# A change to a kernel

A Trainium2 kernel in raw Bass. Each change is traced through the code before it is run; then its result is given, and at the end why.

## The inputs

The reference program's inputs, by name, type and shape:

~~~text
x: float32 [8, 128, 256]
ctx_2048: float32 [8, 128, 256]
L0_xattn_Wh: float32 [2, 128, 128]
L0_xattn_wg_w: float32 [256, 256]
L0_xattn_wo_w: float32 [256, 256]
L0_xattn_gn_gamma: float32 [256]
L0_xattn_gn_beta: float32 [256]
L0_ffn_weight: float32 [256, 256]
L1_xattn_ln_w: float32 [256]
L1_xattn_ln_b: float32 [256]
L1_xattn_wq: float32 [2048, 256]
L1_xattn_wq_scale: float32 []
L1_xattn_q_in_scale: float32 [256]
L1_xattn_wqx: float32 [2048, 256]
L1_xattn_wqx_scale: float32 []
L1_xattn_qx_in_scale: float32 [256]
L1_xattn_wk: float32 [1024, 256]
L1_xattn_wk_scale: float32 []
L1_xattn_k_in_scale: float32 [256]
L1_xattn_wv: float32 [1024, 256]
L1_xattn_wv_scale: float32 []
L1_xattn_v_in_scale: float32 [256]
L1_xattn_w_kv_x: float32 [2048, 256]
L1_xattn_qln_w: float32 [128]
L1_xattn_qln_b: float32 [128]
L1_xattn_kln_w: float32 [128]
L1_xattn_kln_b: float32 [128]
L1_xattn_qxln_w: float32 [128]
L1_xattn_qxln_b: float32 [128]
L1_xattn_kxln_w: float32 [128]
L1_xattn_kxln_b: float32 [128]
L1_xattn_wproj: float32 [256, 4096]
L1_xattn_proj_w_scale: float32 []
L1_xattn_proj_in_scale: float32 []
L1_xattn_proj_smooth: float32 [4096]
L1_ffn_gate_w: float32 [16, 256]
L1_ffn_w1: bfloat16 [16, 176, 256]
L1_ffn_w2: bfloat16 [16, 256, 176]
L1_ffn_w3: bfloat16 [16, 176, 256]
L1_ffn_sw1: bfloat16 [352, 256]
L1_ffn_sw2: bfloat16 [256, 352]
L1_ffn_sw3: bfloat16 [352, 256]
~~~

## The kernel

This version passes the check below. Parts that the changes do not touch are left out, as marked.

~~~python
from contextlib import ExitStack
import concourse.bass as bass
from concourse import mybir
P = 128
F32 = mybir.dt.float32
F32R = mybir.dt.float32r
BF16 = mybir.dt.bfloat16
I16 = mybir.dt.int16
I32 = mybir.dt.int32
ALU = mybir.AluOpType
ACT = mybir.ActivationFunctionType
AX = mybir.AxisListType.X
FP8_MAX = 448.0
FP8_MIN_NORMAL = 2.0 ** -6
MAGIC_F32 = 1.5 * 2.0 ** 20
MAGIC_BF16 = 1.5 * 2.0 ** 4
SEMAPHORES = """
x_loaded ctx_loaded l0w_loaded ffnw_loaded ident_zero consts_ready gn_loaded ln_loaded out_stored
# ... lines 19 to 32 stand in the diff
    NB, S, D = x.shape
    KB = D // P
    H = Wh.shape[0]
    T = NB * S
    NCH = w_all.shape[1] // 512
# ... lines 38 to 40 left out
    CB = wprojT.shape[0] // P
# ... lines 42 to 45 left out
    assert S == P and D == 256 and H == KB and CB == 32
    with ExitStack() as ctx:
        sem = {n: ctx.enter_context(nc.semaphore(n)) for n in SEMAPHORES}
        def sb(name, shape, dt=F32, where=ctx):
            return where.enter_context(nc.sbuf_tensor(name, shape, dt))
        x_tok = sb("x_tok", [P, NB, D])
        ident = sb("ident", [P, P])
        nhalf = sb("nhalf", [P, 8])
        small = sb("small", [P, 512])
        with ExitStack() as a:
# ... lines 56 to 80 stand in the diff
            qkT = sb("qkT", [P, 2, 6, P], where=a)
            prob = sb("prob", [P, 2, 4, P], where=a)
            pTs = sb("pTs", [P, 4, P], where=a)
            yb = sb("yb", [P, 512], BF16, a)
            ym = sb("ym", [P, 512], BF16, a)
            zq = sb("zq", [P, 2, 4, P], BF16, a)
            xn1 = sb("xn1", [P, D], where=a)
            lnT = sb("lnT", [P, KB, P], where=a)
# ... lines 89 to 91 left out
            ctile = sb("ctile", [P, KB, P], where=a)
        with ExitStack() as m:
# ... lines 94 to 106 left out
        bank = [ctx.enter_context(nc.psum_tensor(f"bank{i}", [P, 512], F32)) for i in range(8)]
# ... lines 108 to 119 left out
        mv = cols(48, NB, 2)
        rstd = cols(64, NB)
        amax = cols(72, 16)
        amr = cols(88, 16)
        am4 = cols(104, 16)
# ... lines 125 to 129 left out
        insc = cols(404, KB, 4)
        wsc = cols(140, 4)
        wrow = cols(144, KB, 4)
        rsin = cols(152, 4, KB)
        lnwb = cols(412, 2, KB)
        qlnt = cols(416, 4, 2)
        smt = cols(424, CB)
        rsm = cols(204, CB)
        pjs = cols(236, 2)
        pjp = cols(238, 1)
        wmean = cols(240, 2, 8)
# ... lines 141 to 149 left out
        var8 = cols(330, NB)
# ... lines 151 to 157 left out
        wmean2 = cols(364, 2, 8)
        wkm = cols(380, KB, 16)
        stage_loaded = [sem["stage0_loaded"], sem["stage1_loaded"], sem["stage2_loaded"], sem["stage3_loaded"]]
        experts_loaded = [sem["experts0_loaded"], sem["experts1_loaded"], sem["experts2_loaded"]]
        def after(e, s, n):
            if not isinstance(n, int) or n > 0:
                e.wait_ge(s, n)
        def bc(ap, shape):
# ... lines 166 to 171 stand in the diff
        @block.sync
        def _(sp):
            sp.dma_start(x_tok[:], x.rearrange("b s d -> s b d")).then_inc(sem["x_loaded"], 16)
            sp.dma_start(ctx_all[:], ctxT.rearrange("(k p) t -> p k t", p=P)).then_inc(sem["ctx_loaded"], 16)
            sp.dma_start(wl0[:, 0, :, 0:P], Wh.rearrange("h d e -> d h e")).then_inc(sem["l0w_loaded"], 16)
            sp.dma_start(wl0[:, 1], wg.rearrange("(k p) n -> p k n", p=P)).then_inc(sem["l0w_loaded"], 16)
            sp.dma_start(wl0[:, 2], wo.rearrange("(k p) n -> p k n", p=P)).then_inc(sem["l0w_loaded"], 16)
            sp.dma_start(decay[:], decayT.rearrange("h t s -> t h s")).then_inc(sem["l0w_loaded"], 16)
            sp.dma_start(gb[:, 0], gamma.rearrange("(a n) -> a n", a=1).to_broadcast([P, D])).then_inc(sem["gn_loaded"], 16)
            sp.dma_start(gb[:, 1], beta.rearrange("(a n) -> a n", a=1).to_broadcast([P, D])).then_inc(sem["gn_loaded"], 16)
            sp.dma_start(ffw[:].rearrange("p (k o) q -> p k (o q)", k=KB),
                         ffn_wT.rearrange("(k p) n -> p k n", p=P)).then_inc(sem["ffnw_loaded"], 16)
            sp.dma_start(vectors, channel_vectors).then_inc(sem["ln_loaded"], 16)
            sp.dma_start(wsc, w_scales.rearrange("(a v) -> a v", a=1).to_broadcast([P, 4])).then_inc(sem["ln_loaded"], 16)
            sp.dma_start(pjs, proj_scales.rearrange("(a v) -> a v", a=1).to_broadcast([P, 2])).then_inc(sem["ln_loaded"], 16)
            w_v = w_all.rearrange("(k p) (c n) -> p c k n", p=P, n=512)
# ... lines 188 to 203 stand in the diff
                sp.wait_ge(sem["kv_mm"], b * UN)
                sp.dma_start(ctile[:], c_v[:, :, bass.ds(b * P, P)]).then_inc(sem["ctile_loaded"], 16)
            with sp.Fori(0, NB) as b:
                sp.wait_ge(sem["out_ready"], b + 1)
                sp.dma_start(out.rearrange("b s d -> s b d")[:, bass.ds(b, 1), :], x_tok[:, bass.ds(b, 1), :]).then_inc(sem["out_stored"], 16)
            sp.wait_ge(sem["out_stored"], 16 * NB)
        @block.gpsimd
        def _(pool):
# ... lines 212 to 216 left out
            pool.wait_ge(sem["consts_ready"], 2)
            def power(dst, src, n, ready, count, done):
                pool.wait_ge(ready, count)
                pool.tensor_tensor(dst, src, nhalf[:, 0:n], ALU.pow).then_inc(done, 1)
# ... lines 221 to 234 stand in the diff
                power(nrs[:, 1:2], nvr[:, 1:2], 1, sem["n2_var"], nb1, sem["n2_rstd"])
            def input_y(b1, versions):
                pool.wait_ge(sem["lnT_saved"], KB * b1)
                after(pool, sem["xq_cross_done"], b1 - 1)
                for v in versions:
                    pool.tensor_tensor(n_yb[:, v].rearrange("p (k t) -> p k t", k=KB), lnT[:],
                                       rsin[:, v].unsqueeze(2).to_broadcast([P, KB, P]), ALU.mult).then_inc(sem["n_y"], 1)
            def finish_xq_self(b1):
                pool.wait_ge(sem["n_sum"], b1)
                after(pool, sem["kv_mm"], (b1 - 1) * UN - 1)
                for v in (0, 2, 3):
                    pool.tensor_tensor(xq[:, v].rearrange("p k t -> p (k t)"), n_yb[:, v], n_mg[:, v], ALU.subtract)\
                        .then_inc(sem["xq_self_done"], 1)
            def finish_xq_cross(b1):
                after(pool, sem["kv_mm"], (b1 - 1) * UN)
# ... lines 250 to 259 left out
                                   ALU.mult).then_inc(sem["p_done"], 1)
# ... lines 261 to 283 left out
            pool.wait_ge(sem["kv_mm"], NB * UN)
            pool.dma_start(gw[:], gate_wT.rearrange("(k p) e -> p k e", p=P)).then_inc(sem["g_loaded"], 16)
# ... lines 286 to 294 left out
            power(mrs, mvr, 1, sem["m_var"], 1, sem["m_rstd"])
            with pool.Fori(1, NB) as b:
                power(mrs, mvr, 1, sem["m_var"], b + 1, sem["m_rstd"])
        @block.tensor
        def _(pe):
# ... lines 300 to 318 left out
            for b in range(NB):
                pe.wait_ge(sem["xn_done"], b + 1)
                after(pe, sem["xnT_saved"], b - 1)
                transposed_pair(bank[b % 2], xn[:, b]).then_inc(sem["xnT_mm"], 1)
            pe.wait_ge(sem["kt_saved"], 4)
            for j in range(4):
                half, h = j // 2, j % 2
                pe.wait_ge(sem["xnT_saved"], 4 * half + 4)
                after(pe, sem["qt_saved"], j - 1)
                pe.matmul(bank[2 + j % 2][:, :], wl0[:, 0, h, 0:P], xnT[:, h, half * 512:(half + 1) * 512],
                          start=True, stop=True).then_inc(sem["qt_mm"], 1)
            pe.wait_ge(sem["qt_saved"], 4)
            for h in range(H):
                for b in range(NB):
# ... lines 333 to 338 stand in the diff
                half, h = j // 2, j % 2
# ... lines 340 to 351 stand in the diff
                    after(pe, sem["wyT_saved"], b - 1)
                    transposed_pair(bank[b % 2], xn[:, b]).then_inc(sem["wyT_mm"], 1)
                if b >= 1:
                    c = b - 1
                    pe.wait_ge(sem["wyT_saved"], c + 1)
                    if c >= 2:
                        pe.wait_ge(sem["x1_done"], c - 1)
                    else:
                        pe.wait_ge(sem["o_saved"], 4)
                    for k in range(KB):
                        mm = pe.matmul(bank[4 + c % 2][:, 0:D], xnT[:, k, c * P:(c + 1) * P], wl0[:, 2, k],
                                       start=(k == 0), stop=(k == KB - 1))
# ... lines 364 to 372 stand in the diff
                    c = b - 1
                    pe.wait_ge(sem["xdT_saved"], c + 1)
                    after(pe, sem["f_bf"], c - 1)
                    for k in range(KB):
                        mm = pe.matmul(bank[2 + c % 2][:, 0:D], xnT[:, k, c * P:(c + 1) * P],
                                       ffw[:, 2 * k:2 * k + 2], start=(k == 0), stop=(k == KB - 1))
                    mm.then_inc(sem["f_mm"], 1)
            pe.wait_ge(sem["w_lo"], NCH)
            pe.wait_ge(sem["kvx_done"], KB)
            pe.wait_ge(sem["pj_l"], CB // 4)
            pe.wait_ge(sem["f_bf"], NB)
            pe.wait_ge(sem["xdT_saved"], NB)
            def norm_transpose(b1):
                pe.wait_ge(sem["n2_norm"], b1)
                after(pe, sem["lnT_saved"], KB * (b1 - 1))
                for k in range(KB):
                    mm = pe.transpose(pTk[:, 256 + k * P:256 + (k + 1) * P], xn1[:, k * P:(k + 1) * P], ident[:])
                mm.then_inc(sem["lnT_mm"], 1)
            def project(n, s, b):
                g, cross = s // 2, s % 2
                if s == 0:
                    pe.wait_ge(sem["xq_self_done"], 3 * b + 1)
                if s == 1:
                    pe.wait_ge(sem["xq_cross_done"], b + 1)
                after(pe, sem["qn_done"], n)
                ver = 1 if cross else 0
# ... lines 399 to 401 left out
                mm.then_inc(sem["q_mm"], 1)
                if s == 0:
                    pe.wait_ge(sem["xq_self_done"], 3 * b + 3)
                after(pe, sem["kn_done"], n)
                after(pe, sem["v_saved"], n)
                if s == 1:
                    pe.wait_ge(sem["ctile_loaded"], (b + 1) * 16)
# ... lines 409 to 418 left out
                mm.then_inc(sem["kv_mm"], 1)
            def transpose_qk(n, s):
                pe.wait_ge(sem["qn_done"], n + 1)
                pe.wait_ge(sem["kn_done"], n + 1)
                after(pe, sem["kT_saved"], n)
# ... lines 424 to 426 left out
                mm.then_inc(sem["t_mm"], 1)
            def scores(n, s):
                pe.wait_ge(sem["kT_saved"], n + 1)
                after(pe, sem["exp_done"], n)
                for h in range(4):
                    mm = pe.matmul(pS[:, h * P:(h + 1) * P], qkT[:, s % 2, h], qkT[:, s % 2, 4 + h // 2], start=True, stop=True)
                mm.then_inc(sem["s_mm"], 1)
            def transpose_p(n, s):
                pe.wait_ge(sem["p_done"], n + 1)
                after(pe, sem["pT_saved"], n)
                for h in range(4):
                    mm = pe.transpose(pPT[:, h * P:(h + 1) * P], prob[:, s % 2, h], ident[:])
                mm.then_inc(sem["pt_mm"], 1)
            def values(n, s):
                pe.wait_ge(sem["pT_saved"], n + 1)
                pe.wait_ge(sem["v_saved"], n + 1)
                after(pe, sem["y_out"], n)
# ... lines 444 to 446 left out
                mm.then_inc(sem["o_mm2"], 1)
            def out_proj(n, s, b):
                pe.wait_ge(sem["z_done"], n + 1)
                if s == 0:
                    after(pe, sem["x3_done"], b)
# ... lines 452 to 457 left out
                mm.then_inc(sem["r_mm"], 1)
# ... lines 459 to 474 left out
                    pe.wait_ge(sem["lnT_saved"], KB * (b + 2))
# ... lines 476 to 478 left out
            pe.wait_ge(sem["lnT_saved"], KB)
# ... lines 480 to 486 left out
            pe.wait_ge(sem["x3_done"], NB)
            pe.wait_ge(sem["g_loaded"], 16)
            pa, pb2, ph, pacc, pmix = bank[0:2], bank[2:4], bank[4:6], bank[6], bank[7]
            def gate_and_transpose(b):
                pe.wait_ge(sem["m_norm"], b + 1)
                after(pe, sem["g_exp"], b)
                for k in range(KB):
                    mm = pe.transpose(pmix[:, k * P:(k + 1) * P], mn[:, k * P:(k + 1) * P], ident[:])
                mm.then_inc(sem["mT_mm"], 1)
                pe.wait_ge(sem["mT_saved"], b + 1)
                for k in range(KB):
                    mm = pe.matmul(pmix[:, 256:256 + NE], mT[:, k], gw[:, k], start=(k == 0), stop=(k == KB - 1))
                mm.then_inc(sem["g_mm"], 1)
            def up(n, p, b):
                if p == 0:
                    pe.wait_ge(sem["mT_lo"], b + 1)
                    pe.wait_ge(sem["mT_hi"], b + 1)
# ... lines 504 to 506 left out
                for ab, o, done in ((0, pa, sem["up_a"]), (1, pb2, sem["up_b"])):
# ... lines 508 to 518 left out
                mm.then_inc(sem["hT_mm"], 1)
# ... lines 520 to 529 left out
                mm.then_inc(sem["down_mm"], 1)
# ... lines 531 to 552 left out
        def _(act):
            copy = nc.scalar.activation
            for j in range(4):
                h, half = j // 2, j % 2
                act.wait_ge(sem["kt_mm"], j + 1)
                copy(KT[:, h, half * 512:(half + 1) * 512], bank[2 + j % 2][:, :], ACT.Copy).then_inc(sem["kt_saved"], 1)
            for j in range(4):
# ... lines 560 to 609 stand in the diff
                for k in range(KB):
                    copy(lnT[:, k], pTk[:, 256 + k * P:256 + (k + 1) * P], ACT.Identity,
                         scale=lnwb[:, 0, k:k + 1], bias=lnwb[:, 1, k:k + 1]).then_inc(sem["lnT_saved"], 1)
            def squares(n, s):
                after(act, sem["ssq_k"], n)
                act.wait_ge(sem["q_mm"], n + 1)
                copy(sq[:, 0:4], pQ[:, :].rearrange("p (h n) -> p h n", n=P), ACT.Square).then_inc(sem["sq_q"], 1)
                act.wait_ge(sem["kv_mm"], n + 1)
                copy(sq[:, 4:6], pKV[:, 0:256].rearrange("p (h n) -> p h n", n=P), ACT.Square).then_inc(sem["sq_k"], 1)
            def save_v(n, s):
                after(act, sem["o_mm2"], n - 3)
                copy(vv[:, s % 4], pKV[:, 256:512], ACT.Copy).then_inc(sem["v_saved"], 1)
            def save_qkT(n, s):
                act.wait_ge(sem["t_mm"], n + 1)
                after(act, sem["s_mm"], n - 1)
                v = 2 * (s % 2)
                copy(qkT[:, s % 2, 0:4], pTq[:, :].rearrange("p (h n) -> p h n", n=P), ACT.Identity,
                     scale=qlnt[:, v, 0:1], bias=qlnt[:, v, 1:2])
                copy(qkT[:, s % 2, 4:6], pTk[:, 0:256].rearrange("p (h n) -> p h n", n=P), ACT.Identity,
                     scale=qlnt[:, v + 1, 0:1], bias=qlnt[:, v + 1, 1:2]).then_inc(sem["kT_saved"], 1)
            def exps(n, s):
                act.wait_ge(sem["negmax_done"], n + 1)
                after(act, sem["pt_mm"], n - 1)
# ... lines 633 to 635 left out
                mm.then_inc(sem["exp_done"], 1)
            def save_pT(n, s):
                act.wait_ge(sem["pt_mm"], n + 1)
                after(act, sem["o_mm2"], n)
                copy(pTs[:], pPT[:, :].rearrange("p (h n) -> p h n", n=P), ACT.Copy).then_inc(sem["pT_saved"], 1)
# ... lines 641 to 663 left out
            act.wait_ge(sem["x3_done"], NB)
            def m_prepare(b):
                act.wait_ge(sem["mT_mm"], b + 1)
                after(act, sem["g_mm"], b)
                after(act, sem["mT_lo"], b)
                copy(mT[:], pmix[:, 0:256].rearrange("p (k t) -> p k t", k=KB), ACT.Copy).then_inc(sem["mT_saved"], 1)
                act.wait_ge(sem["g_mm"], b + 1)
                after(act, sem["g_sig"], b)
                copy(gt[:, 0, 0:NE], pmix[:, 256:256 + NE], ACT.Exp, scale=-1.0).then_inc(sem["g_exp"], 1)
            def split_x(b):
                act.wait_ge(sem["mT_saved"], b + 1)
                after(act, sem["up_b"], b * PAIRS)
                copy(mTh[:], mT[:], ACT.Copy).then_inc(sem["mT_hi"], 1)
            def silu(n, p):
                back = {0: 1, 1: 3}.get(p, 2)
                act.wait_ge(sem["up_a"], n + 1)
# ... lines 680 to 683 left out
                act.wait_ge(sem["hT_mm"], n + 1)
                after(act, sem["down_mm"], n - back + 1)
# ... lines 686 to 706 left out
        def _(dve):
            V = nc.vector
            def done(ins, s, n):
                ins.then_inc(s, 1)
# ... lines 711 to 817 stand in the diff
                carry_wait()
                done(V.bn_aggr(nmv[:, 0], nst[:, 0]), sem["n_stats"], 2 * b1)
                V.tensor_scalar(nvr[:, 0:1], nmv[:, 0, 1:2], 1e-5, None, ALU.add).then_inc(sem["n_var"], 1)
            def normalise_x2(b, b1):
                dve.wait_ge(sem["n_rstd"], b1)
                after(dve, sem["lnT_mm"], b1 - 1)
                done(V.tensor_scalar(xn1[:], tile_of(b), nmv[:, 0, 0:1], nrs[:, 0:1], ALU.subtract, ALU.mult), sem["n_norm"], b1)
                done(V.bn_stats(nst[:, 1], xn1[:]), sem["n2_stats"], 2 * b1 - 1)
                carry_wait()
                done(V.bn_aggr(nmv[:, 1], nst[:, 1]), sem["n2_stats"], 2 * b1)
                V.tensor_scalar(nvr[:, 1:2], nmv[:, 1, 1:2], 1e-5, None, ALU.add).then_inc(sem["n2_var"], 1)
            def normalise_x3(b1):
                dve.wait_ge(sem["n2_rstd"], b1)
                V.tensor_scalar(xn1[:], xn1[:], nmv[:, 1, 0:1], nrs[:, 1:2], ALU.subtract, ALU.mult).then_inc(sem["n2_norm"], 1)
            def quantise_x(b1):
                dve.wait_ge(sem["n_y"], 4 * b1)
# ... lines 834 to 836 left out
                V.tensor_tensor(n_yb[:], n_yb[:], n_mg[:], ALU.add).then_inc(sem["n_sum"], 1)
            def variances(n, s):
                dve.wait_ge(sem["sq_q"], n + 1)
# ... lines 840 to 846 left out
                after(dve, sem["t_mm"], n)
                r = rst[:, s % 2]
                V.tensor_tensor(qn[:, 0:4], pQ[:, :].rearrange("p (h n) -> p h n", n=P),
                                r[:, 0:4].unsqueeze(2).to_broadcast([P, 4, P]), ALU.mult).then_inc(sem["qn_done"], 1)
                dve.wait_ge(sem["rstd_k"], n + 1)
                dve.wait_ge(sem["v_saved"], n + 1)
                V.tensor_tensor(qn[:, 4:6], pKV[:, 0:256].rearrange("p (h n) -> p h n", n=P),
                                r[:, 4:6].unsqueeze(2).to_broadcast([P, 2, P]), ALU.mult).then_inc(sem["kn_done"], 1)
            def row_max(n, s):
                dve.wait_ge(sem["s_mm"], n + 1)
                done(V.tensor_reduce(mxs[:, s % 2], pS[:, :].rearrange("p (h n) -> p h n", n=P), AX, ALU.max), sem["max_done"], n + 1)
                V.tensor_scalar(nmx[:, s % 2], mxs[:, s % 2], -SCALE, None, ALU.mult).then_inc(sem["negmax_done"], 1)
            def invert_sum(n, s):
                dve.wait_ge(sem["exp_done"], n + 1)
# ... lines 861 to 863 left out
                dve.wait_ge(sem["o_mm2"], n + 1)
                V.tensor_tensor(yb[:].rearrange("p (h n) -> p h n", n=P), pO[:, :].rearrange("p (h n) -> p h n", n=P),
                                rsm[:, c0:c0 + 4].unsqueeze(2).to_broadcast([P, 4, P]), ALU.mult).then_inc(sem["y_out"], 1)
            def finish_quantise(n, s):
                y, z = yb[:], zq[:, s % 2].rearrange("p j t -> p (j t)")
                dve.wait_ge(sem["y_out"], n + 1)
# ... lines 870 to 873 left out
                after(dve, sem["r_mm"], n - 1)
                V.tensor_tensor(z, y, ym[:], ALU.subtract).then_inc(sem["z_done"], 1)
# ... lines 876 to 1000 left out
def kernel(**inputs):
# ... lines 1002 to 1007 left out
    NB, S, D = x.shape
    H = g["L0_xattn_Wh"].shape[0]
# ... lines 1010 to 1012 left out
    decay = np.where(expo[None] <= 0, gam[:, None, None] ** expo[None], np.float32(0.0)).astype(np.float32)
    decay = (decay / np.sqrt(decay.sum(axis=-1))[:, None, :]).astype(np.float32)
# ... lines 1015 to 1049 left out
~~~

## The check

Each version is built for the chip and then run in the instruction-level simulator with its race detector on. The run must end, and the outputs must be finite and agree with the reference within bounds. A version can fail by a data race, a semaphore race, a deadlock, NaN or inf, wrong values, a read of memory that it has not written, or a refusal by the build. The simulator fills memory that was never written with NaN and refuses most reads of bytes that still belong to an earlier tile. The race detector takes semaphore waits and drains, with what follows from them, as order. Queue order serves between TensorE's matmuls and transposes, except in the row-tile case below; on another engine it does not order a compute instruction's write after an earlier compute instruction's read, whatever the distance. It also counts as data races, when nothing orders them, two engines on one PSUM bank and 32-partition quadrant, reads included; two matmuls from different row tiles of one tiling mode into one bank and quadrant; and two Pool instructions in which different Q7 cores both read or both write the same 16 partitions, the cores being counted from each operand's start partition. A wait on an engine's compute instruction covers its earlier compute instructions. Most reads of SBUF or PSUM bytes last written under another tensor's name are refused, padding included.

## Change 1, to the kernel above

~~~diff
--- before.py
+++ after.py
@@ -19,14 +19,14 @@
 a_stats a_var a_rstd xn_done kt_mm kt_saved v_mm v_saved0 xnT_mm xnT_saved qt_mm qt_saved at_mm
 at_tmp at_done o_mm o_saved o_stats o_var o_rstd w_mm wy_done wyT_mm wyT_saved l0_mm x1_done f_stats
 f_var f_rstd xd_done xdT_mm xdT_saved f_mm f_bf x2_done w_amax w_all wd_done stage0_loaded
-stage1_loaded stage2_loaded stage3_loaded w_mean w_mscaled w_centred w_hi w_lo tab_done kvx_loaded
-kvx_mean kvx_scaled kvx_done pj_h pj_r pj_m pj_l n_stats n_var n_rstd n_norm n2_stats n2_var n2_rstd
-n2_norm lnT_mm lnT_saved n_y ctile_loaded q_mm kv_mm t_mm s_mm pt_mm o_mm2 r_mm sq_q v_saved exp_done
-pT_saved qn_done kn_done kT_saved max_done negmax_done p_done y_out z_done x3_done g_loaded m_stats
-m_var m_rstd m_norm mT_mm mT_saved mT_hi mT_lo g_mm g_exp g_one g_sig g_dw up_a up_b hT_mm down_mm
+stage1_loaded stage2_loaded stage3_loaded w_mean w_centred w_hi w_lo tab_done kvx_loaded kvx_mean
+kvx_done pj_h pj_r pj_m pj_l n_stats n_var n_rstd n_norm n2_stats n2_var n2_rstd n2_norm lnT_mm
+lnT_saved n_y ctile_loaded q_mm kv_mm t_mm s_mm pt_mm o_mm2 r_mm sq_q v_saved exp_done pT_saved
+qn_done kn_done kT_saved max_done negmax_done p_done y_out z_done x3_done g_loaded m_stats m_var
+m_rstd m_norm mT_mm mT_saved mT_hi mT_lo g_mm g_exp g_one g_sig g_dw up_a up_b hT_mm down_mm
 silu_done h_done hT_hi hT_lo out_ready g_step n_step wd_step xd_step y_step y_step0 rinv_done var_q
 rstd_q var_k rstd_k ssq_k sq_k ssq_q experts0_loaded experts1_loaded experts2_loaded xq_cross_done
-n_sum xq_self_done
+n_sum xq_self_done w_scaled amr_ready xs_done xr_done w_sum y_done amax_step kvx_sum
 """.split()
 def build(nc, x, ctxT, Wh, wg, wo, gamma, beta, decayT, ffn_wT, channel_vectors, w_all, w_scales,
           w_kvxT, wprojT, proj_scales, gate_wT, w13T, w2T, out):
@@ -56,25 +56,24 @@
             w_hi = sb("w_hi", [P, NCH, KB, 512], F32R, a)
             w_lo = sb("w_lo", [P, NCH, KB, 512], F32R, a)
             with ExitStack() as l0:
-                xn = sb("xn", [P, NB, D], where=l0)
-                xnT = sb("xnT", [P, KB, T], where=l0)
                 ctx_all = sb("ctx_all", [P, KB, T], where=l0)
                 QT = sb("QT", [P, H, T], where=l0)
                 KT = sb("KT", [P, H, T], where=l0)
                 V0 = sb("V0", [P, H, NB, P], where=l0)
+                decay = sb("decay", [P, H, P], where=l0)
+                AT = sb("AT", [P, 2, H, P], where=l0)
+                sb("rest_of_wpj", [P, 3328], where=l0)
                 O0 = sb("O0", [P, NB, H, P], where=l0)
                 wl0 = sb("wl0", [P, 3, KB, D], where=l0)
                 gb = sb("gb", [P, 2, D], where=l0)
-                decay = sb("decay", [P, H, P], where=l0)
-                AT = sb("AT", [P, 2, H, P], where=l0)
+                stage = sb("stage", [P, 4, 1024], where=l0)
+                xn = sb("xn", [P, NB, D], where=l0)
+                xnT = sb("xnT", [P, KB, T], where=l0)
                 ffw = sb("ffw", [P, 4, P], where=l0)
                 ffm = sb("ffm", [P, 4, P], where=l0)
                 fbf = sb("fbf", [P, 2, D], BF16, where=l0)
+            wpj = sb("wpj", [P, 3, CB, D], BF16, a)
             wkvx = sb("wkvx", [P, KB, 2048], where=a)
-            wpj = sb("wpj", [P, 3, CB, D], BF16, a)
-            with ExitStack() as st:
-                sb("beyond_l0", [P, 2304], where=st)
-                stage = sb("stage", [P, 4, 1024], where=st)
             qn = sb("qn", [P, 6, P], where=a)
             sq = sb("sq", [P, 6, P], where=a)
             vv = sb("vv", [P, 4, 256], where=a)
@@ -166,6 +165,8 @@
             return ap.to_broadcast(shape)
         def tile_of(b):
             return x_tok[:].rearrange("p b d -> p (b d)")[:, bass.ds(b * D, D)]
+        def W_of(b):
+            return bank[(2, 3, 7, 6)[b // 2]][:, (b % 2) * D:(b % 2 + 1) * D]
         def quantised_row(t):
             return t.unsqueeze(2).to_broadcast([P, t.shape[1], P])
         block = ctx.enter_context(nc.Block())
@@ -188,16 +189,18 @@
             for c in range(NCH):
                 after(sp, sem["w_lo"], c - 3)
                 sp.dma_start(stage[:, c % 4].rearrange("p (k n) -> p k n", k=KB), w_v[:, c]).then_inc(stage_loaded[c % 4], 16)
-            sp.wait_ge(sem["x2_done"], NB)
-            sp.dma_start(wkvx[:], w_kvxT.rearrange("(k p) n -> p k n", p=P)).then_inc(sem["kvx_loaded"], 16)
             pj_v = wprojT.rearrange("(g c p) n -> p g c n", p=P, c=4)
             for g in range(CB // 4):
                 if g < 4:
                     sp.wait_ge(sem["w_lo"], NCH - 3 + g)
                 else:
                     sp.wait_ge(sem["pj_l"], g - 3)
+                if g == 4:
+                    sp.wait_ge(sem["l0_mm"], NB)
+                    sp.wait_ge(sem["wy_done"], NB)
+                    sp.dma_start(wkvx[:], w_kvxT.rearrange("(k p) n -> p k n", p=P)).then_inc(sem["kvx_loaded"], 16)
                 sp.dma_start(stage[:, g % 4].rearrange("p (c n) -> p c n", c=4), pj_v[:, g]).then_inc(stage_loaded[g % 4], 16)
-            sp.wait_ge(sem["pj_l"], CB // 4)
+            sp.wait_ge(sem["x2_done"], NB)
             c_v = ctxT.rearrange("(k p) t -> p k t", p=P)
             sp.dma_start(ctile[:], c_v[:, :, 0:P]).then_inc(sem["ctile_loaded"], 16)
             with sp.Fori(1, NB) as b:
@@ -221,14 +224,52 @@
             power(rstd, var8, NB, sem["a_var"], 1, sem["a_rstd"])
             pool.wait_ge(sem["w_amax"], 1)
             pool.partition_all_reduce(wmx, wmax, P, bass.bass_isa.ReduceOp.max).then_inc(sem["w_all"], 1)
-            power(rstd, var8, NB, sem["o_var"], 1, sem["o_rstd"])
-            power(rstd, var8, NB, sem["f_var"], 1, sem["f_rstd"])
-            for c in range(NCH - 2):
-                pool.wait_ge(stage_loaded[c % 4], 16 * (c // 4 + 1))
-                pool.wait_ge(sem["w_mscaled"], c + 1)
+            def centre(c):
+                pool.wait_ge(sem["w_mean"], c + 1)
                 v = stage[:, c % 4].rearrange("p (h n) -> p h n", n=P)
                 pool.tensor_tensor(v, v, wmean2[:, c % 2].unsqueeze(2).to_broadcast([P, 8, P]),
                                    ALU.subtract).then_inc(sem["w_centred"], 1)
+            def rest(c):
+                pool.wait_ge(sem["w_hi"], c + 1)
+                pool.tensor_tensor(w_lo[:, c].rearrange("p k n -> p (k n)"), stage[:, c % 4],
+                                   w_hi[:, c].rearrange("p k n -> p (k n)").bitcast(F32), ALU.subtract).then_inc(sem["w_lo"], 1)
+            def proj_rest(g):
+                src = stage[:, g % 4].rearrange("p (c n) -> p c n", c=4)
+                pool.wait_ge(sem["pj_h"], g + 1)
+                pool.tensor_tensor(src, src, wpj[:, 0, 4 * g:4 * g + 4], ALU.subtract).then_inc(sem["pj_r"], 1)
+            def proj_last(g):
+                src = stage[:, g % 4].rearrange("p (c n) -> p c n", c=4)
+                pool.wait_ge(sem["pj_m"], g + 1)
+                pool.tensor_tensor(wpj[:, 2, 4 * g:4 * g + 4], src, wpj[:, 1, 4 * g:4 * g + 4], ALU.subtract).then_inc(sem["pj_l"], 1)
+            def half_power(h):
+                a = slice(NB // 2 * h, NB // 2 * (h + 1))
+                power(rstd[:, a], var8[:, a], NB // 2, sem["o_var"], h + 1, sem["o_rstd"])
+            def pair_power(q):
+                a = slice(2 * q, 2 * q + 2)
+                power(rstd[:, a], var8[:, a], 2, sem["f_var"], q + 1, sem["f_rstd"])
+            centre(0)
+            for c in range(1, 6):
+                centre(c)
+                rest(c - 1)
+            half_power(0)
+            half_power(1)
+            for c in range(6, 10):
+                centre(c)
+                rest(c - 1)
+            for c in range(9, NCH):
+                rest(c)
+            proj_rest(0)
+            for g in range(1, CB // 4):
+                proj_rest(g)
+                proj_last(g - 1)
+                if g % 2 == 0:
+                    pair_power(g // 2 - 1)
+            proj_last(CB // 4 - 1)
+            pair_power(3)
+            for k in range(KB):
+                pool.wait_ge(sem["kvx_mean"], k + 1)
+                wk = wkvx[:, k, 0:1024].rearrange("p (h n) -> p h n", n=P)
+                pool.tensor_tensor(wk, wk, wkm[:, k, 8:16].unsqueeze(2).to_broadcast([P, 8, P]), ALU.subtract).then_inc(sem["kvx_done"], 1)
             def norm_power(nb1):
                 power(nrs[:, 0:1], nvr[:, 0:1], 1, sem["n_var"], nb1, sem["n_rstd"])
             def norm2_power(nb1):
@@ -333,6 +374,12 @@
                     mm = pe.matmul(bank[6][:, h * P:(h + 1) * P], KT[:, h, b * P:(b + 1) * P],
                                    QT[:, h, b * P:(b + 1) * P], start=(b == 0), stop=(b == NB - 1))
             mm.then_inc(sem["at_mm"], 1)
+            def gates(b):
+                for k in range(KB):
+                    mm = pe.matmul(W_of(b), xnT[:, k, b * P:(b + 1) * P], wl0[:, 1, k], start=(k == 0), stop=(k == KB - 1))
+                mm.then_inc(sem["w_mm"], 1)
+            for b in range(2):
+                gates(b)
             pe.wait_ge(sem["at_done"], 1)
             pe.wait_ge(sem["v_saved0"], 4)
             for j in range(4):
@@ -340,12 +387,10 @@
                 after(pe, sem["o_saved"], j - 1)
                 pe.matmul(bank[4 + j % 2][:, :], AT[:, 1, h], V0[:, h, 4 * half:4 * half + 4, :],
                           start=True, stop=True).then_inc(sem["o_mm"], 1)
-            for b in range(NB):
-                after(pe, sem["wy_done"], b - 1)
-                for k in range(KB):
-                    mm = pe.matmul(bank[2 + b % 2][:, 0:D], xnT[:, k, b * P:(b + 1) * P], wl0[:, 1, k],
-                                   start=(k == 0), stop=(k == KB - 1))
-                mm.then_inc(sem["w_mm"], 1)
+            for b in range(2, NB):
+                if b == 6:
+                    pe.wait_ge(sem["at_tmp"], 1)
+                gates(b)
             for b in range(NB + 1):
                 if b < NB:
                     pe.wait_ge(sem["wy_done"], b + 1)
@@ -364,9 +409,10 @@
                     mm.then_inc(sem["l0_mm"], 1)
             pe.wait_ge(sem["wd_done"], 1)
             pe.wait_ge(sem["wyT_saved"], NB)
+            pe.wait_ge(sem["wy_done"], NB)
             for b in range(NB + 1):
                 if b < NB:
-                    pe.wait_ge(sem["xd_done"], 1)
+                    pe.wait_ge(sem["xd_done"], b // 2 + 1)
                     after(pe, sem["xdT_saved"], b - 1)
                     transposed_pair(bank[b % 2], xn[:, b]).then_inc(sem["xdT_mm"], 1)
                 if b >= 1:
@@ -560,50 +606,80 @@
                 act.wait_ge(sem["v_mm"], j + 1)
                 copy(V0[:, :, 2 * j:2 * j + 2, :].rearrange("p h b e -> p b h e"),
                      bank[4 + j % 2][:, :].rearrange("p (b h e) -> p b h e", b=2, h=2), ACT.Copy).then_inc(sem["v_saved0"], 1)
-            def saved_transposes(mm, done):
-                for b in range(NB):
-                    act.wait_ge(mm, b + 1)
-                    copy(xnT[:, :, b * P:(b + 1) * P], bank[b % 2][:, 0:D].rearrange("p (k t) -> p k t", k=KB),
-                         ACT.Copy).then_inc(done, 1)
-            saved_transposes(sem["xnT_mm"], sem["xnT_saved"])
+            def leading(c):
+                if c < NCH - 2:
+                    act.wait_ge(sem["w_centred"], c + 1)
+                else:
+                    act.wait_ge(sem["w_scaled"], c + 1)
+                copy(w_hi[:, c].rearrange("p k n -> p (k n)"), stage[:, c % 4], ACT.Copy).then_inc(sem["w_hi"], 1)
+            def proj_part(g, i):
+                if i == 0:
+                    act.wait_ge(stage_loaded[g % 4], 16 * (NCH // 4 + g // 4 + 1))
+                    after(act, sem["o_mm"], 4)
+                else:
+                    act.wait_ge(sem["pj_r"], g + 1)
+                copy(wpj[:, i, 4 * g:4 * g + 4], stage[:, g % 4].rearrange("p (c n) -> p c n", c=4), ACT.Copy)\
+                    .then_inc(sem[("pj_h", "pj_m")[i]], 1)
+            def save_transpose(b, mm, done):
+                act.wait_ge(mm, b + 1)
+                copy(xnT[:, :, b * P:(b + 1) * P], bank[b % 2][:, 0:D].rearrange("p (k t) -> p k t", k=KB),
+                     ACT.Copy).then_inc(done, 1)
+            for b in range(NB):
+                save_transpose(b, sem["xnT_mm"], sem["xnT_saved"])
+            leading(0)
+            leading(1)
             for j in range(4):
                 half, h = j // 2, j % 2
                 act.wait_ge(sem["qt_mm"], j + 1)
                 copy(QT[:, h, half * 512:(half + 1) * 512], bank[2 + j % 2][:, :], ACT.Copy).then_inc(sem["qt_saved"], 1)
+            leading(2)
+            leading(3)
             for j in range(4):
                 half, h = j // 2, j % 2
                 act.wait_ge(sem["o_mm"], j + 1)
                 copy(O0[:, 4 * half:4 * half + 4, h, :], bank[4 + j % 2][:, :].rearrange("p (b e) -> p b e", b=4),
                      ACT.Copy).then_inc(sem["o_saved"], 1)
+            for c in range(4, 7):
+                leading(c)
             act.wait_ge(sem["w_mm"], NB)
-            saved_transposes(sem["wyT_mm"], sem["wyT_saved"])
-            act.wait_ge(sem["l0_mm"], NB)
-            for b in range(NB + 1):
-                if b < NB:
-                    act.wait_ge(sem["xdT_mm"], b + 1)
-                    copy(xnT[:, :, b * P:(b + 1) * P], bank[b % 2][:, 0:D].rearrange("p (k t) -> p k t", k=KB),
-                         ACT.Copy).then_inc(sem["xdT_saved"], 1)
-                if b >= 1:
-                    c = b - 1
+            for b in range(NB):
+                save_transpose(b, sem["wyT_mm"], sem["wyT_saved"])
+            for c in range(7, NCH):
+                leading(c)
+            def scale_blocks(q, ready, factor, done):
+                act.wait_ge(ready, q + 1)
+                for i in range(4):
+                    v = xn[:, 2 * q + i // KB, (i % KB) * P:(i % KB + 1) * P]
+                    mm = copy(v, v, ACT.Copy, scale=factor[:, 4 * q + i:4 * q + i + 1])
+                mm.then_inc(done, 1)
+            def save_xd(q):
+                for b in (2 * q, 2 * q + 1):
+                    act.wait_ge(sem["l0_mm"], b + 1)
+                    save_transpose(b, sem["xdT_mm"], sem["xdT_saved"])
+            def round_result(q):
+                for c in (2 * q, 2 * q + 1):
                     act.wait_ge(sem["f_mm"], c + 1)
                     after(act, sem["x2_done"], c - 1)
                     copy(fbf[:, c % 2], bank[2 + c % 2][:, 0:D], ACT.Copy).then_inc(sem["f_bf"], 1)
-            act.wait_ge(sem["tab_done"], 1)
-            for c in range(NCH):
-                if c < NCH - 2:
-                    act.wait_ge(sem["w_centred"], c + 1)
-                else:
-                    act.wait_ge(stage_loaded[c % 4], 16 * (c // 4 + 1))
-                ver = 0 if c < 4 else 1 if c < 8 else 2 if c < 10 else 3
-                for k in range(KB):
-                    copy(w_hi[:, c, k], stage[:, c % 4, k * 512:(k + 1) * 512], ACT.Copy,
-                         scale=wrow[:, k, ver:ver + 1]).then_inc(sem["w_hi"], 1)
-            for g in range(CB // 4):
-                act.wait_ge(stage_loaded[g % 4], 16 * (NCH // 4 + g // 4 + 1))
-                src = stage[:, g % 4].rearrange("p (c n) -> p c n", c=4)
-                copy(wpj[:, 0, 4 * g:4 * g + 4], src, ACT.Copy).then_inc(sem["pj_h"], 1)
-                act.wait_ge(sem["pj_r"], g + 1)
-                copy(wpj[:, 1, 4 * g:4 * g + 4], src, ACT.Copy).then_inc(sem["pj_m"], 1)
+            proj_part(0, 0)
+            for t in range(4 + 3):
+                if t < 4:
+                    scale_blocks(t, sem["amr_ready"], amr, sem["xs_done"])
+                if 1 <= t < 5:
+                    scale_blocks(t - 1, sem["xr_done"], am4, sem["xd_done"])
+                if 2 <= t < 6:
+                    save_xd(t - 2)
+                if 3 <= t:
+                    round_result(t - 3)
+                if t < 4:
+                    proj_part(2 * t, 1)
+                    for g in (2 * t + 1, 2 * t + 2):
+                        if g < CB // 4:
+                            proj_part(g, 0)
+                            if g == 2 * t + 1:
+                                proj_part(g, 1)
+            act.wait_ge(sem["pj_l"], CB // 4)
+            act.wait_ge(sem["x2_done"], NB)
             def norm_affine(b1):
                 act.wait_ge(sem["lnT_mm"], b1)
                 after(act, sem["n_y"], 4 * (b1 - 1))
@@ -711,107 +787,131 @@
                 dve.wait_ge(s, n)
             def carry_wait():
                 V.memset(scratch, 0.0)
-            def statistics(src, s_stats, s_var, eps):
-                for b in range(NB):
+            def statistics(src, a, s_stats, n, s_var, eps):
+                for b in a:
                     mm = V.bn_stats(stats[:, b], src[:, b])
-                done(mm, s_stats, 1)
-                for b in range(NB):
+                done(mm, s_stats, n + 1)
+                for b in a:
                     mm = V.bn_aggr(mv[:, b], stats[:, b])
-                done(mm, s_stats, 2)
-                V.tensor_scalar(var8, mv[:, :, 1], eps, None, ALU.add).then_inc(s_var, 1)
+                done(mm, s_stats, n + 2)
+                V.tensor_scalar(var8[:, a[0]:a[-1] + 1], mv[:, a[0]:a[-1] + 1, 1], eps, None, ALU.add).then_inc(s_var, 1)
+            def scaled(c):
+                dve.wait_ge(stage_loaded[c % 4], 16 * (c // 4 + 1))
+                ver = 0 if c < 4 else 1 if c < 8 else 2 if c < 10 else 3
+                for k in range(KB):
+                    v = stage[:, c % 4, k * 512:(k + 1) * 512]
+                    mm = V.tensor_scalar(v, v, wrow[:, k, ver:ver + 1], None, ALU.mult)
+                mm.then_inc(sem["w_scaled"], 1)
+                if c < NCH - 2:
+                    dve.wait_ge(sem["w_scaled"], c + 1)
+                    after(dve, sem["w_centred"], c - 1)
+                    done(V.tensor_reduce(wmean[:, c % 2], stage[:, c % 4].rearrange("p (h n) -> p h n", n=P), AX, ALU.add), sem["w_sum"], c + 1)
+                    V.tensor_scalar(wmean2[:, c % 2], wmean[:, c % 2], 1.0 / P, None, ALU.mult).then_inc(sem["w_mean"], 1)
             dve.wait_ge(sem["x_loaded"], 16)
-            statistics(x_tok, sem["a_stats"], sem["a_var"], 1e-5)
+            statistics(x_tok, range(NB), sem["a_stats"], 0, sem["a_var"], 1e-5)
             dve.wait_ge(sem["ffnw_loaded"], 16)
             V.tensor_reduce(wmax, ffw[:], AX, ALU.max, apply_absolute_value=True).then_inc(sem["w_amax"], 1)
+            dve.wait_ge(sem["ln_loaded"], 16 * 3)
+            V.tensor_tensor(wrow, insc, wsc.unsqueeze(1).to_broadcast([P, KB, 4]), ALU.mult)
+            V.reciprocal(rsin, insc.rearrange("p k v -> p v k"))
+            V.reciprocal(rsm, smt)
+            done(V.tensor_tensor(pjp, pjs[:, 0:1], pjs[:, 1:2], ALU.mult), sem["tab_done"], 1)
             dve.wait_ge(sem["a_rstd"], 1)
             for b in range(NB):
                 V.tensor_scalar(xn[:, b], x_tok[:, b], mv[:, b, 0:1], rstd[:, b:b + 1], ALU.subtract, ALU.mult).then_inc(sem["xn_done"], 1)
+            scaled(0)
+            scaled(1)
             dve.wait_ge(sem["w_all"], 1)
             done(V.tensor_scalar(wmx, wmx, 1e-4, None, ALU.max), sem["wd_step"], 1)
             done(V.reciprocal(wrc, wmx), sem["wd_step"], 2)
             done(V.tensor_scalar(wrc, wrc, FP8_MAX, None, ALU.mult), sem["wd_step"], 3)
             done(V.tensor_scalar(wmx, wmx, 1.0 / FP8_MAX, None, ALU.mult), sem["wd_step"], 4)
             done(V.tensor_tensor(ffw[:], ffw[:], quantised_row(wrc), ALU.mult), sem["wd_step"], 5)
+            scaled(2)
             done(V.tensor_scalar(ffm[:].bitcast(I32), ffw[:].bitcast(I32), 0x7F800000, None, ALU.bitwise_and), sem["wd_step"], 6)
             done(V.tensor_scalar(ffm[:], ffm[:], FP8_MIN_NORMAL, MAGIC_F32, ALU.max, ALU.mult), sem["wd_step"], 7)
             done(V.tensor_tensor(ffw[:], ffw[:], ffm[:], ALU.add), sem["wd_step"], 8)
+            scaled(3)
             done(V.tensor_tensor(ffw[:], ffw[:], ffm[:], ALU.subtract), sem["wd_step"], 9)
             V.tensor_tensor(ffw[:], ffw[:], quantised_row(wmx), ALU.mult).then_inc(sem["wd_done"], 1)
-            dve.wait_ge(sem["ln_loaded"], 16 * 3)
-            V.tensor_tensor(wrow, insc, wsc.unsqueeze(1).to_broadcast([P, KB, 4]), ALU.mult)
-            V.reciprocal(rsin, insc.rearrange("p k v -> p v k"))
-            V.reciprocal(rsm, smt)
-            V.tensor_tensor(pjp, pjs[:, 0:1], pjs[:, 1:2], ALU.mult).then_inc(sem["tab_done"], 1)
             dve.wait_ge(sem["at_mm"], 1)
             done(V.scalar_tensor_tensor(AT[:, 0], bank[6][:, 0:256].rearrange("p (h s) -> p h s", h=H), SCALE, decay[:],
                                         ALU.mult, ALU.mult), sem["at_tmp"], 1)
             done(V.scalar_tensor_tensor(AT[:, 1], AT[:, 0], -1.0, AT[:, 0], ALU.mult, ALU.max), sem["at_tmp"], 2)
             V.tensor_scalar(AT[:, 1], AT[:, 1], 1.0, None, ALU.max).then_inc(sem["at_done"], 1)
-            dve.wait_ge(sem["o_saved"], 4)
+            for c in range(4, 6):
+                scaled(c)
             O_rows = O0[:].rearrange("p b h e -> p b (h e)")
-            statistics(O_rows, sem["o_stats"], sem["o_var"], 1e-3)
-            dve.wait_ge(sem["o_rstd"], 1)
-            for b in range(NB):
-                mm = V.tensor_scalar(O_rows[:, b], O_rows[:, b], mv[:, b, 0:1], rstd[:, b:b + 1], ALU.subtract, ALU.mult)
-            done(mm, sem["y_step0"], 1)
+            halves = [range(NB // 2), range(NB // 2, NB)]
+            for i, a in enumerate(halves):
+                dve.wait_ge(sem["o_saved"], 2 * i + 2)
+                statistics(O_rows, a, sem["o_stats"], 2 * i, sem["o_var"], 1e-3)
             dve.wait_ge(sem["gn_loaded"], 32)
-            done(V.tensor_tensor(O_rows, O_rows, gb[:, 0].unsqueeze(1).to_broadcast([P, NB, D]), ALU.mult), sem["y_step0"], 2)
-            done(V.tensor_tensor(O_rows, O_rows, gb[:, 1].unsqueeze(1).to_broadcast([P, NB, D]), ALU.add), sem["y_step0"], 3)
+            for i, a in enumerate(halves):
+                for b in a:
+                    mm = V.scalar_tensor_tensor(O_rows[:, b], O_rows[:, b], mv[:, b, 0:1], gb[:, 0], ALU.subtract, ALU.mult)
+                mm.then_inc(sem["y_step0"], 1)
+            for i, a in enumerate(halves):
+                dve.wait_ge(sem["o_rstd"], i + 1)
+                dve.wait_ge(sem["y_step0"], 2)
+                for b in a:
+                    mm = V.scalar_tensor_tensor(O_rows[:, b], O_rows[:, b], rstd[:, b:b + 1], gb[:, 1], ALU.mult, ALU.add)
+                mm.then_inc(sem["y_done"], 1)
+            dve.wait_ge(sem["y_done"], 2)
             dve.wait_ge(sem["xnT_mm"], NB)
             for b in range(NB):
-                dve.wait_ge(sem["w_mm"], b + 1)
-                V.scalar_tensor_tensor(xn[:, b], bank[2 + b % 2][:, 0:D], 0.0, O_rows[:, b], ALU.max, ALU.mult).then_inc(sem["wy_done"], 1)
-            for b in range(NB):
-                dve.wait_ge(sem["l0_mm"], b + 1)
-                V.tensor_tensor(x_tok[:, b], bank[4 + b % 2][:, 0:D], x_tok[:, b], ALU.add).then_inc(sem["x1_done"], 1)
-            dve.wait_ge(sem["x1_done"], NB)
-            statistics(x_tok, sem["f_stats"], sem["f_var"], 1e-5)
-            dve.wait_ge(sem["f_rstd"], 1)
-            for b in range(NB):
-                mm = V.tensor_scalar(xn[:, b], x_tok[:, b], mv[:, b, 0:1], rstd[:, b:b + 1], ALU.subtract, ALU.mult)
-            done(mm, sem["xd_step"], 1)
-            blocks = xn[:].rearrange("p b (k n) -> p (b k) n", k=KB)
-            Mg = O0[:].rearrange("p b h e -> p (b h) e")
-            done(V.tensor_reduce(amax, blocks, AX, ALU.max, apply_absolute_value=True), sem["xd_step"], 2)
-            done(V.tensor_scalar(amax, amax, 1e-4, None, ALU.max), sem["xd_step"], 3)
-            done(V.reciprocal(amr, amax), sem["xd_step"], 4)
-            done(V.tensor_scalar(amr, amr, FP8_MAX, None, ALU.mult), sem["xd_step"], 5)
-            V.tensor_scalar(am4, amax, 1.0 / FP8_MAX, None, ALU.mult)
-            done(V.tensor_tensor(blocks, blocks, quantised_row(amr), ALU.mult), sem["xd_step"], 6)
-            done(V.tensor_scalar(Mg.bitcast(I32), blocks.bitcast(I32), 0x7F800000, None, ALU.bitwise_and), sem["xd_step"], 7)
-            done(V.tensor_scalar(Mg, Mg, FP8_MIN_NORMAL, MAGIC_F32, ALU.max, ALU.mult), sem["xd_step"], 8)
-            done(V.tensor_tensor(blocks, blocks, Mg, ALU.add), sem["xd_step"], 9)
-            done(V.tensor_tensor(blocks, blocks, Mg, ALU.subtract), sem["xd_step"], 10)
-            V.tensor_tensor(blocks, blocks, quantised_row(am4), ALU.mult).then_inc(sem["xd_done"], 1)
-            for b in range(NB):
+                dve.wait_ge(sem["w_mm"], b // 2 * 2 + 2)
+                V.scalar_tensor_tensor(xn[:, b], W_of(b), 0.0, O_rows[:, b], ALU.max, ALU.mult).then_inc(sem["wy_done"], 1)
+            for c in range(6, 10):
+                scaled(c)
+            def add_first(q):
+                for b in (2 * q, 2 * q + 1):
+                    dve.wait_ge(sem["l0_mm"], b + 1)
+                    V.tensor_tensor(x_tok[:, b], bank[4 + b % 2][:, 0:D], x_tok[:, b], ALU.add).then_inc(sem["x1_done"], 1)
+                dve.wait_ge(sem["x1_done"], 2 * q + 2)
+                statistics(x_tok, (2 * q, 2 * q + 1), sem["f_stats"], 2 * q, sem["f_var"], 1e-5)
+            Mg = ffm[:]
+            def blocks_of(q):
+                return xn[:, 2 * q:2 * q + 2].rearrange("p b (k n) -> p (b k) n", k=KB)
+            def greatest(q):
+                dve.wait_ge(sem["f_rstd"], q + 1)
+                for b in (2 * q, 2 * q + 1):
+                    mm = V.tensor_scalar(xn[:, b], x_tok[:, b], mv[:, b, 0:1], rstd[:, b:b + 1], ALU.subtract, ALU.mult)
+                done(mm, sem["amax_step"], 4 * q + 1)
+                a = slice(4 * q, 4 * q + 4)
+                done(V.tensor_reduce(amax[:, a], blocks_of(q), AX, ALU.max, apply_absolute_value=True), sem["amax_step"], 4 * q + 2)
+                done(V.tensor_scalar(amax[:, a], amax[:, a], 1e-4, None, ALU.max), sem["amax_step"], 4 * q + 3)
+                done(V.reciprocal(amr[:, a], amax[:, a]), sem["amax_step"], 4 * q + 4)
+                V.tensor_scalar(amr[:, a], amr[:, a], FP8_MAX, None, ALU.mult)
+                V.tensor_scalar(am4[:, a], amax[:, a], 1.0 / FP8_MAX, None, ALU.mult).then_inc(sem["amr_ready"], 1)
+            def rounded(q):
+                v = blocks_of(q)
+                dve.wait_ge(sem["xs_done"], q + 1)
+                after(dve, sem["xr_done"], q)
+                done(V.tensor_scalar(Mg.bitcast(I32), v.bitcast(I32), 0x7F800000, None, ALU.bitwise_and), sem["xd_step"], 3 * q + 1)
+                done(V.tensor_scalar(Mg, Mg, FP8_MIN_NORMAL, MAGIC_F32, ALU.max, ALU.mult), sem["xd_step"], 3 * q + 2)
+                done(V.tensor_tensor(v, v, Mg, ALU.add), sem["xd_step"], 3 * q + 3)
+                V.tensor_tensor(v, v, Mg, ALU.subtract).then_inc(sem["xr_done"], 1)
+            def add_second(b):
                 dve.wait_ge(sem["f_bf"], b + 1)
                 V.tensor_tensor(x_tok[:, b], fbf[:, b % 2], x_tok[:, b], ALU.add).then_inc(sem["x2_done"], 1)
-            dve.wait_ge(sem["x2_done"], NB)
-            dve.wait_ge(sem["tab_done"], 1)
-            for c in range(NCH):
-                dve.wait_ge(stage_loaded[c % 4], 16 * (c // 4 + 1))
-                ver = 0 if c < 4 else 1 if c < 8 else 2 if c < 10 else 3
-                if c < NCH - 2:
-                    after(dve, sem["w_centred"], c - 1)
-                    done(V.tensor_reduce(wmean[:, c % 2], stage[:, c % 4].rearrange("p (h n) -> p h n", n=P), AX, ALU.add), sem["w_mean"], c + 1)
-                    V.tensor_scalar(wmean2[:, c % 2], wmean[:, c % 2], 1.0 / P, None, ALU.mult).then_inc(sem["w_mscaled"], 1)
-                dve.wait_ge(sem["w_hi"], 2 * (c + 1))
-                for k in range(KB):
-                    mm = V.scalar_tensor_tensor(w_lo[:, c, k], stage[:, c % 4, k * 512:(k + 1) * 512], wrow[:, k, ver:ver + 1],
-                                                w_hi[:, c, k].bitcast(F32), ALU.mult, ALU.subtract)
-                mm.then_inc(sem["w_lo"], 1)
+            for q in range(6):
+                if q < 4:
+                    add_first(q)
+                    if q < 2:
+                        scaled(10 + q)
+                if 1 <= q < 5:
+                    greatest(q - 1)
+                if 2 <= q:
+                    rounded(q - 2)
             dve.wait_ge(sem["kvx_loaded"], 16)
             for k in range(KB):
                 wk = wkvx[:, k, 0:1024].rearrange("p (h n) -> p h n", n=P)
-                done(V.tensor_reduce(wkm[:, k, 0:8], wk, AX, ALU.add), sem["kvx_mean"], k + 1)
-                done(V.tensor_scalar(wkm[:, k, 8:16], wkm[:, k, 0:8], 1.0 / P, None, ALU.mult), sem["kvx_scaled"], k + 1)
-                V.tensor_tensor(wk, wk, wkm[:, k, 8:16].unsqueeze(2).to_broadcast([P, 8, P]), ALU.subtract).then_inc(sem["kvx_done"], 1)
-            for g in range(CB // 4):
-                src = stage[:, g % 4].rearrange("p (c n) -> p c n", c=4)
-                dve.wait_ge(sem["pj_h"], g + 1)
-                V.tensor_tensor(src, src, wpj[:, 0, 4 * g:4 * g + 4], ALU.subtract).then_inc(sem["pj_r"], 1)
-                dve.wait_ge(sem["pj_m"], g + 1)
-                V.tensor_tensor(wpj[:, 2, 4 * g:4 * g + 4], src, wpj[:, 1, 4 * g:4 * g + 4], ALU.subtract).then_inc(sem["pj_l"], 1)
+                done(V.tensor_reduce(wkm[:, k, 0:8], wk, AX, ALU.add), sem["kvx_sum"], k + 1)
+                V.tensor_scalar(wkm[:, k, 8:16], wkm[:, k, 0:8], 1.0 / P, None, ALU.mult).then_inc(sem["kvx_mean"], 1)
+            for b in range(NB):
+                add_second(b)
+            dve.wait_ge(sem["x2_done"], NB)
             dve.wait_ge(sem["pj_l"], CB // 4)
             def normalise_x1(b, b1):
                 done(V.bn_stats(nst[:, 0], tile_of(b)), sem["n_stats"], 2 * b1 - 1)
~~~

### Trace

1. The hunks in order:
 - Semaphores: `w_mscaled` and `kvx_scaled` go; `w_scaled amr_ready xs_done xr_done w_sum y_done amax_step kvx_sum` arrive.
 - Layout: `l0` is reordered, `stage` moves inside it, and `wpj` now precedes `wkvx`.
 - `W_of(b)` maps gate outputs to banks 2, 3, 7, 6, two per bank.
 - SP: the `wkvx` load moves into the projection loop at g == 4.
 - Pool: takes over w centring, `w_lo`, `pj_r`, `pj_l` and `kvx_done`; the powers for `o_rstd` and `f_rstd` are split into halves and pairs.
 - PE: gates are split around `o_mm`; `xd_done` is waited in pairs.
 - ACT: `leading`, `proj_part`, `scale_blocks`, `save_xd` and `round_result` are interleaved.
 - DVE: `scaled(c)`, split statistics, `add_first`, `greatest`, `rounded`, and `Mg` moved to `ffm`.

2. Layout, with T = 1024, NB = 8, KB = H = 2. `ctx_all`, `QT`, `KT` and `V0` take 8 KiB each, `decay` 1, `AT` 2 and the filler 3328*4 = 13 KiB: 48 KiB. `wpj` is 3*32*256*2 = 49152 bytes, also 48 KiB. `O0` 8 + `wl0` 6 + `gb` 2 = 16 KiB, exactly `wkvx`. Does `wpj` overwrite anything live? `proj_part(g, 0)` waits `o_mm` 4. PE issued those after `at_mm` and after waiting `at_done`, so the readers of K, Q, V, decay and AT are covered. `wkvx` lands after `l0_mm` 8 and `wy_done` 8, which cover `wl0`, `O0` and `gb`. Closed.

3. PSUM. Gates 0 and 1 write bank 2 after `pe.wait_ge(sem["qt_saved"], 4)`; gates 6 and 7 write bank 6 after `at_tmp` 1, the DVE read of that bank. DVE reads a bank only at `b // 2 * 2 + 2`, when both matmul groups of the pair are complete. The second group's `start` clears bits, not data, as the Trainium skill's PSUM page states, so the first result stays. The later `f_mm` into banks 2 and 3 follows `wy_done` 8. Closed.

4. Stage chunks. Slot c % 4 is reloaded at `w_lo` ≥ c-3, so chunk c-4 has been finished by `rest`. `wmean2` slot c % 2 is rewritten after `w_centred` ≥ c-1, so `centre(c-2)` is complete. In-place scaling is followed by the `w_scaled` wait before the reduce. For chunks 10 and 11, ACT waits `w_scaled` directly. `wrow` is complete at the `tab_done` wait. Scaling before centring gives the same linear result. Closed.

5. Can the early streams stall each other?
 - `scaled(4)` needs load 4, hence `w_lo` 1: `rest(0)` after `leading(0)`. Met.
 - `leading(2)` needs `scaled(2)`, which needs `w_all`, issued by Pool before `centre(0)`. Met.
 - `half_power(0)` needs `o_var` 1, after `o_saved` 2; ACT reaches that after `leading(3)`, which needs only `scaled(3)`. Met.
 - `centre(6)` needs `scaled(6)` after `wy_done`; the gates need nothing of ACT beyond `o_saved`. Met.

6. The middle: PE at c = 2 waits `x1_done` 1, so DVE must get past `scaled(9)`. That needs load 9 (`w_lo` 6, `rest(5)`, `leading(5)`) and `w_centred` 8 (`centre(7)`). Pool runs centre 6, rest 5, centre 7, so both arrive. `add_first(0)` gives `x1_done` 2. `scaled(10)` needs `w_lo` 7, from `leading(6)`, which ACT ran before the wyT saves. `add_first(1)` gives `x1_done` 4. `scaled(11)` needs `w_lo` 8, from `leading(7)`, which sits after all eight wyT saves. PE issues transposes of b = 7 before its c = 6 wait, and c = 5 needs only `x1_done` 4. Met. No stall here.

7. Next on DVE, at q = 1: `greatest(0)` begins `dve.wait_ge(sem["f_rstd"], q + 1)`, that is 1. Who supplies it? Only `pair_power(0)` increments `f_rstd` first; the old whole-array power is deleted. Pool reaches it here:
 `proj_rest(0)`
 `for g in range(1, CB // 4): proj_rest(g); proj_last(g - 1); if g % 2 == 0: pair_power(g // 2 - 1)`
 With CB // 4 = 8, g = 1 runs `proj_rest(1)` and `proj_last(0)` with no power. g = 2 runs `proj_rest(2)`, `proj_last(1)`, then `pair_power(0)`. So before `pair_power(0)`, Pool needs `pj_h` 2 and 3, and `pj_m` 1 and 2.

8. Does ACT give `pj_h` 2 by then? After `leading(11)` ACT issues `proj_part(0, 0)`, making `pj_h` 1. Then at t = 0 the first call is `scale_blocks(t, sem["amr_ready"], amr, sem["xs_done"])`, whose first line is `act.wait_ge(ready, q + 1)`: `amr_ready` ≥ 1. Only afterwards, in the same trip, come `proj_part(0, 1)` (`pj_m` 1) and `proj_part(1, 0)` (`pj_h` 2). `amr_ready` 1 is incremented only at the end of `greatest(0)`.

9. The circle closed by hand: Pool at `proj_rest(1)` waits `pj_h` 2; ACT, which would raise it, waits `amr_ready` 1; DVE, which would raise that, waits `f_rstd` 1; Pool would raise that only two projection groups later. Could any stream skip ahead? Each engine's wait blocks its own later instructions, and the three queues hold these calls unconditionally. An increment elsewhere? `pj_h` comes only from `proj_part(g, 0)`, and `power(..., sem["f_rstd"])` appears only in `pair_power`. `f_var` 1 is already there from `add_first(0)`, so the power is ready but sits behind the blocked wait. No line frees it.

10. Could something fail before that point? The split O statistics wait `o_stats` 1 to 4 in step; `y_step0` 2 precedes the second pass; `y_done` 2 precedes the product. `var8` is rewritten for f after `o_rstd` was waited. `xn` is overwritten after `xnT_mm` 8. `ffm` as `Mg` would be protected by `wd_step` 9 and `xr_done`. Pool operands are all in SBUF and start at partition 0. No earlier fault is found. `Mg`, `add_second` and the moved kvx reduction lie beyond the stall.

11. Weighing: layout, PSUM and stage order close. The cycle of step 9 holds on every schedule and involves fixed counts, so the forecast is a hang with Pool, ACT and DVE waiting on one another at the first pair of the feed-forward quantisation.

Verdict before the run: it deadlocks (chance of passing: 3 in 100).

### Result

The version deadlocked.

~~~text
DeadlockException: Deadlock detected!
simulate(): machine quiescent with 42 timeline(s) still parked — deadlock:
  core 0 I-206: parked on SemWait { wait: SyncWait { sync_type: semaphore, id: 159, ant_name: Some("pj_h"), wait_mode: sem_ge_imm, wait_value: Some(2), wait_reg: None }, receive_overhead_ns: 35 }
  core 0 I-2871: parked on SemWait { wait: SyncWait { sync_type: semaphore, id: 239, ant_name: Some("amr_ready"), wait_mode: sem_ge_imm, wait_value: Some(1), wait_reg: None }, receive_overhead_ns: 8 }
[cut]
~~~

## Trying a fix

Step 9 found this fault: I-206's `pj_h` 2 is Pool in `proj_rest(1)`, and I-2871's `amr_ready` 1 is ACT in `scale_blocks(0)`; the rest of the message is cut. Pool must issue each `pair_power(q)` after at most `proj_rest(2q)` and `proj_last(2q - 1)`, for all four pairs.

~~~diff
--- before.py
+++ after.py
@@ -260,11 +260,11 @@
                 rest(c)
             proj_rest(0)
+            pair_power(0)
             for g in range(1, CB // 4):
                 proj_rest(g)
                 proj_last(g - 1)
                 if g % 2 == 0:
-                    pair_power(g // 2 - 1)
+                    pair_power(g // 2)
             proj_last(CB // 4 - 1)
-            pair_power(3)
             for k in range(KB):
                 pool.wait_ge(sem["kvx_mean"], k + 1)
~~~

Pair q now asks for at most `pj_h` 2q+1 and `pj_m` 2q, all issued by ACT before `scale_blocks(q)`. The four powers still run once each, in order. `f_var` q+1 comes before `greatest(q)` on DVE, and the g == 4 load needs only `x1_done` 6, already given by `add_first(2)`. The remaining risk is a race or wrong value that the stall hid, in `Mg`, the late kvx reduction or the reused space; none was found in the printed lines. Chance of passing: 86 in 100.

The patched version passed the check.

The run confirms that the reordered powers end the deadlock and that no race or wrong value shows behind it; the patched version was not run on a chip. The patch cures the fault and gives up no part of the change. The forecast's g == 4 load "needs only `x1_done` 6" is false: SP also waits `pj_l` 1 and `wy_done` 8, and `x1_done` 6 enters through `l0_mm` 8. The patch's three edits were tested together.

## Why change 1 failed

The deciding rule comes from the code: a wait blocks everything behind it in its engine's stream, so a producer must not stand behind a wait whose supplier follows that producer's consumer. Before the change, one whole-array `f_rstd` power stood ahead of Pool's weight loop, and the projection remainders ran on DVE, so the power waited for none of them. A chip would hang as well, since the Trainium skill's debugging page names unsatisfiable semaphore waits as a cause of hangs.

The trace in hindsight. Steps 7 to 9 decided it; the run of the patched version bears them out.

Step 1 is false in one clause: Pool does not take over the centring of `w`, because the old Pool loop that incremented `w_centred` already did it. The deadlock does not turn on this.

Step 5 is false in one clause: `leading(3)`, "which needs only `scaled(3)`". Its own wait is `w_centred` 4, so it also needs Pool's `centre(3)`. That call stands behind `rest(1)`, which needs `w_hi` 2 from `leading(1)`. Those are all reached, so its "Met" holds.

The parked Pool wait shows that Pool got past `rest(11)`, so the chunk pipeline did not stall, as steps 5 and 6 concluded. Step 10 left `Mg`, `add_second` and the moved kvx reduction beyond the stall; the patched version ran through them and passed.

To carry over. When whole-array work is split into pieces and interleaved with another stream on several in-order engines, write out each engine's call order. For every piece, check that its producer is issued before any wait whose supplier stands behind that piece's consumer.
